# A change to a kernel

A Trainium2 kernel in raw Bass. Each change is traced through the code before it is run; then its result is given, and at the end why.

## The inputs

From the reference program:

~~~python
kernel_name = 'mk_early_fusion_d2_tok_img768_r4_c56a71'
~~~

The reference program's inputs, by name, type and shape:

~~~text
x: float32 [32, 12, 224, 224]
txt: float32 [32, 77, 192]
L0_tok_channel_weights: float32 [12, 192]
L0_attn_Wqkv: float32 [576, 192]
L0_attn_Wproj: float32 [192, 192]
L0_attn_bproj: float32 [192]
L0_attn_s_q: float32 []
L0_attn_s_k: float32 []
L0_attn_s_v: float32 []
L0_attn_s_attn: float32 []
L0_attn_s_after: float32 []
L0_ffn_g1: float32 [192]
L0_ffn_b1: float32 [192]
L0_ffn_g2: float32 [192]
L0_ffn_b2: float32 [192]
L0_ffn_Wr: float32 [192]
L0_ffn_br: float32 []
L0_ffn_Wq: float32 [192, 192]
L0_ffn_bq: float32 [192]
L0_ffn_Wk: float32 [192, 192]
L0_ffn_bk: float32 [192]
L0_ffn_Wv: float32 [192, 192]
L0_ffn_bv: float32 [192]
L0_ffn_Wo: float32 [192, 192]
L0_ffn_bo: float32 [192]
L0_ffn_Wm: float32 [192, 192]
L0_ffn_bm: float32 [192]
L0_ffn_W1: float32 [192, 768]
L0_ffn_bf1: float32 [768]
L0_ffn_W2: float32 [768, 192]
L0_ffn_bf2: float32 [192]
L1_attn_qkv_w: float32 [576, 192]
L1_attn_qkv_b: float32 [576]
L1_attn_qkv_B: float32 [576, 192]
L1_attn_proj_w: float32 [192, 192]
L1_attn_proj_b: float32 [192]
L1_attn_proj_B: float32 [192, 192]
L1_ffn_shared_gate: float32 [192, 384]
L1_ffn_shared_up: float32 [192, 384]
L1_ffn_shared_down: float32 [384, 192]
L1_ffn_routed_gate: float32 [3, 192, 384]
L1_ffn_routed_up: float32 [3, 192, 384]
L1_ffn_routed_down: float32 [3, 384, 192]
L1_ffn_router_w: float32 [192, 3]
L1_ffn_routing_bias: float32 [3]
~~~

## The kernel

This version passes the check below. Parts that the changes do not touch are left out, as marked.

~~~python
from contextlib import ExitStack
import numpy as np
import concourse.bass as bass
from concourse import mybir
F32 = mybir.dt.float32
BF16 = mybir.dt.bfloat16
ALU = mybir.AluOpType
ACT = mybir.ActivationFunctionType
AX = mybir.AxisListType
BATCH, CH, IMG, PATCH, D, TXT = 32, 12, 224, 16, 192, 77
GRID = IMG // PATCH
IMG_TOK = GRID * GRID
T = IMG_TOK + TXT
NC_ = 3
TC = T // NC_
KC = 96
NK = D // KC
H, HD = 12, 16
HK = KC // HD
HP = 32
NG = 3
CUT = 137
W2C = T + CUT
MIX = 64
SEL = 41
F0, F1, NEXP = 768, 384, 4
EPS = 1e-5
MAGIC = 12582912.0
OFF = 128.0
HALF_ROWS = PATCH // 2
XP = 112
XG = CH * GRID * 2 // XP
TAIL = IMG_TOK - 2 * TC
Q_PARTS = (0, 0, 1, 0, 2, 1)
K_PARTS = (0, 1, 0, 2, 0, 1)
SROWS = HD * len(Q_PARTS)
STACK_DMAS = 16 * 2 * len(Q_PARTS)
def attend(k):
    m = 4 * (k - 1)
    return (f"a0.{k} " + (f"pv.{k - 2} " if k > 1 else "") + f"mx.{m} mx.{m + 1} cl.{k - 1} mx.{m + 2} mx.{m + 3} "
            + (f"og.{(k - 5) // 4} " if k in (5, 9) else ""))
TURN = (f"""
dy.0 cw pd fd tok ey.3 n4s ez.3 ey.4 n4n n4f n0s ez.4 n0n ey.5 ez.5 qk1.0 n0f qk1.1 qk0.0 qk0.1 v0 v2 ey.6 vs ez.6
dy.1 a0.0 {"".join(attend(k) for k in range(1, 10))} a0.10 pv.8 cl.9 mt a0.11 pv.9 ey.7 cl.10 pv.10 cl.11 pv.11 ez.7
ey.8 og.2 ez.8 pr0 n1s dy.2 n1n a2.0 a2.1 n2n pw.0 a2.2 pw.1 a2.3 pw.2 a2.4 pw.3 os.0 pool.0 n2f gate rta k1 a2.5 pw.4
a2.6 pk0 gt pk1 rtb s1.0 s1.1 v1 pw.5 ob.0 t1.0 t1.1 pool.1 a2.7 pw.6 c1 a2.8 ct pw.7 os.1 wo pool.2 a2.9 mg n3s pw.8
a2.10 a2.11 pw.9 pw.10 n3n ob.1 pw.11 n3f os.2 ey.9 ey.10 ez.9 ob.2 ey.11 ez.10 f0.0 ez.11 f0.1 pr1 f0.2 n5s n5n dy.3
n5f rtr ex.0 ex.1 em.0 ex.2 em.1 em.2
""").split()
LAYER0 = set("pool tok n0s n0n n0f qk0 v0 vs a0 cl pv og pr0 n1s n1n n2n n2f gate k1 v1 rta rtb pk0 gt pk1 s1 t1 c1 ct "
             "wo mg n3s n3n n3f pd f0".split())
OTHERS = {"ey", "ez", "dy", "cw"}
def part_of(wanted):
    return [x for x in TURN if wanted(x.split(".")[0])]
FIRST = ["first.0", "first.1", "first.2"] + part_of(lambda x: x in LAYER0)
SECOND = part_of(lambda x: x not in OTHERS)
LAST = part_of(lambda x: x not in LAYER0)
REST = part_of(lambda x: x in OTHERS)
def pair_of(name, k):
    return "AB"[(k + (name in ("a0", "cl"))) % 2]
def areas(stage):
    name, _, k = stage.partition(".")
    if name in ("a0", "a2", "qk0", "qk1", "s1", "f0", "ex", "ey", "t1"):
        return [pair_of(name, int(k))]
    if name in ("pv", "pw"):
        return [] if int(k) % 4 != 3 else ["M" if name == "pv" else "N"]
    return {"tok": ["M"], "n0f": ["M"], "v0": ["M"], "vs": ["M"], "pr0": ["M"], "n2f": ["M"], "gate": ["M"],
            "k1": ["A"], "v1": ["M"], "rta": ["A", "M"], "rtb": ["M"], "pk0": ["M"], "gt": ["B"], "pk1": ["M"],
            "c1": ["M"], "ct": ["M"], "wo": ["M"], "mg": ["M", "A"], "n3f": ["M"], "fd": ["M"],
            "n4f": ["N"], "mx": ["N"], "v2": ["N"], "mt": ["N"], "ob": ["N"], "pr1": ["N"], "n5f": ["N"], "rtr": ["N"],
            "dy": ["N"]}.get(name, [])
def count(stages, area):
    return sum(areas(x).count(area) for x in stages)
VECTOR_STEPS, POOL_STEPS, CONSTS = 45, 7, 27
def early_fusion(nc, ins, out):
    pooled_dram = nc.dram_tensor("pooled_dram", (BATCH, CH, GRID, 2, GRID), F32).ap()
    ctx = ExitStack()
    with ctx:
        def sb(name, shape, dt=F32):
            return ctx.enter_context(nc.sbuf_tensor(name, shape, dt))
        def within(base, at, shape, dt=F32):
            size = int(np.prod(shape[1:])) * mybir.dt.size(dt) // 4
            assert int(np.prod(shape[1:])) * mybir.dt.size(dt) % 4 == 0 and at + size <= base.shape[1], shape
            view = base[0:shape[0], at:at + size].bitcast(dt)
            names = "abcd"[:len(shape) - 1]
            return view.rearrange(f"p ({' '.join(names)}) -> p {' '.join(names)}",
                                  **dict(zip(names[1:], shape[2:]))) if len(shape) > 2 else view
        def sem(name):
            return ctx.enter_context(nc.semaphore(name))
        area = {x: ctx.enter_context(nc.psum_tensor(f"area_{x.lower()}", [128, 2, 512], F32)) for x in "ABMN"}
        A, B, M, N = (area[x] for x in "ABMN")
        def by_token(x, width=D):
            return area[x][0:TC, :, :].rearrange("p b (h n) -> p (b h) n", h=2)[:, 0:NC_, 0:width]
        def by_channel(x, n=T):
            return area[x][0:KC, :, 0:n]
        ident = sb("ident", [128, 128])
        ones = sb("ones", [128, 128])
        ones_b = sb("ones_b", [128, 1], BF16)
        minus_half = sb("minus_half", [128, NC_])
        ranks = sb("ranks", [128, SEL])
        earlier = sb("earlier", [TC, NC_, T], BF16)
        sum_row = sb("sum_row", [128, 128])
        head_mask = sb("head_mask", [KC, HK])
        scal = sb("scal", [128, 16])
        cw = sb("cw", [CH, D])
        w_qk0 = sb("w_qk0", [KC, NK, 2 * D])
        w_v0 = sb("w_v0", [KC, NK, D])
        w_p0 = sb("w_p0", [128, 3, NG, D], BF16)
        rows = sb("rows", [TC, 10, D])
        bproj0, g1, b1, bv0, bo, g2, b2, bf2, bv1, bproj1 = [rows[:, i, :] for i in range(10)]
        w_r = sb("w_r", [KC, NK])
        w_f = sb("w_f", [KC, NK, 5, D])
        W_Q, W_K, W_V, W_O, W_M = range(5)
# ... lines 114 to 124 left out
        b_router = sb("b_router", [TC, 3])
        img = sb("img", [XP, XG, HALF_ROWS * IMG])
        part = sb("part", [XP, XG, GRID])
        scratch0 = sb("scratch0", [128, F0 // 128 * T])
        halves = sb("halves", [CH, GRID, 2, GRID])
        pooled = sb("pooled", [CH, IMG_TOK])
        h0 = sb("h0", [TC, NC_, D])
# ... lines 132 to 178 left out
        hb1 = sb("hb1", [TC, NC_, D])
        scratch2 = sb("scratch2", [128, NC_ * D])
        xn1 = within(scratch2, 0, [TC, NC_, D])
        oS = within(scratch2, 0, [128, T])
        rec2 = within(scratch2, T, [128, T])
        xT1 = sb("xT1", [KC, NK, T])
        xT2 = sb("xT2", [KC, NK, T])
        stats1 = sb("stats1", [TC, NC_, 6])
        mv1 = sb("mv1", [TC, NC_, 2])
        rstd1 = sb("rstd1", [TC, NC_])
        hid1 = sb("hid1", [128, 6, T])
        q1s = sb("q1s", [SROWS + 2, H, T], BF16)
        k1s = sb("k1s", [SROWS + 2, H, T], BF16)
        v2 = sb("v2", [KC, NC_, H, HP])
        mx = sb("mx", [TC, H * NC_])
        mrow = sb("mrow", [H, 2, T], BF16)
        pT_both = sb("pT_both", [KC, 2 * 2 * W2C])
        pT = [within(pT_both, i * 2 * W2C, [KC, 2, W2C]) for i in range(2)]
        x32 = within(pT_both, 0, [KC, 2, NK, T])
        oN = sb("oN", [128, NG, T])
        sg = sb("sg", [128, 2, T])
        lg = sb("lg", [TC, NC_, 3])
        er = sb("er", [TC, NC_, 3])
        pr = sb("pr", [TC, NC_, 3])
        cmp_ = sb("cmp", [TC, NC_, 6])
        cwt = sb("cwt", [TC, NC_, 3])
        tot = sb("tot", [TC, NC_])
        outb = sb("outb", [TC, NC_, D])
        full = {a: sem(f"{a.lower()}_full") for a in area}
        taken = {a: sem(f"{a.lower()}_taken") for a in area}
        vector_step, pool_step, waits_apart = sem("vector_step"), sem("pool_step"), sem("waits_apart")
        weights_in, zeroed, consts_ready, weights_ready = (sem(x) for x in (
            "weights_in", "zeroed", "consts_ready", "weights_ready"))
        image_in = [sem(f"image_in{i}") for i in range(XG)]
        text_in, halves_out, halves_in, out_done = sem("text_in"), sem("halves_out"), sem("halves_in"), sem("out_done")
        q0_in, k0_in, stack_in, mrow_in = sem("q0_in"), sem("k0_in"), sem("stack_in"), sem("mrow_in")
        part_ready = sem("part_ready")
        stats_ready, rstd_ready, xn_ready = ([sem(f"{x}{l}") for l in range(2)]
                                             for x in ("stats_ready", "rstd_ready", "xn_ready"))
        clamped, pv0_used, pv2_used, o0_ready, oN_ready, silu_ready = (sem(x) for x in (
            "clamped", "pv0_used", "pv2_used", "o0_ready", "oN_ready", "silu_ready"))
        smx_ready = sem("smx_ready")
        x32_ready, parts_ready = sem("x32_ready"), sem("parts_ready")
        (pooled_ready, hb0_ready, q0_ready, k0_ready, v0_ready, vsum_ready, spread_ready, mean_ready,
         pick_ready, qblk_ready, hs_ready, res0_ready, h_ready, hb1_ready, mrow_ready, lg_ready, er_ready,
         out_ready) = (sem(x) for x in (
             "pooled_ready hb0_ready q0_ready k0_ready v0_ready vsum_ready spread_ready mean_ready "
             "pick_ready qblk_ready hs_ready res0_ready h_ready hb1_ready mrow_ready lg_ready er_ready "
             "out_ready").split())
        S_Q, S_K, S_V, S_ATT, S_AFT, BR, R_Q, R_K, R_V, C_P, C_O, N_BR, TMP, NOTE = range(14)
        def col(c, n=128):
            return scal[0:n, c:c + 1]
        loads = []
        def load(dst, src):
            loads.append((dst, src))
        for c, name in ((S_Q, "s_q"), (S_K, "s_k"), (S_V, "s_v"), (S_ATT, "s_attn"), (S_AFT, "s_after")):
            load(col(c), ins[f"L0_attn_{name}"].partition_broadcast(128))
        load(col(BR), ins["L0_ffn_br"].partition_broadcast(128))
        load(cw[:, :], ins["L0_tok_channel_weights"])
        def chan(a):
            return a.rearrange("(k p) n -> p k n", p=KC)
        load(w_qk0[:, :, :], chan(ins["L0_attn_Wqkv"][:, 0:2 * D]))
        load(w_qk1[:, :, :], chan(ins["L1_attn_qkv_w"][:, 0:2 * D]))
        load(w_v0[:, :, :], chan(ins["L0_attn_Wqkv"][:, 2 * D:3 * D]))
        load(w_v1[:, :, :], chan(ins["L1_attn_qkv_w"][:, 2 * D:3 * D]))
        for dst, name in ((w_p0f, "L0_attn_Wproj"), (w_p1, "L1_attn_proj_w")):
            wp = ins[name].rearrange("(g j d) n -> j d g n", g=NG, d=HD)
            for j in range(4):
                load(dst[HP * j:HP * j + HD, :, :], wp[j])
        for i, name in enumerate(("L0_attn_bproj", "L0_ffn_g1", "L0_ffn_b1", "L0_ffn_bv", "L0_ffn_bo", "L0_ffn_g2",
                                  "L0_ffn_b2", "L0_ffn_bf2", None, "L1_attn_proj_b")):
            src = ins[name] if name else ins["L1_attn_qkv_b"][2 * D:3 * D]
            load(rows[:, i, :], src.partition_broadcast(TC))
        load(w_r[:, :], ins["L0_ffn_Wr"].rearrange("(k p) -> p k", p=KC))
# ... lines 253 to 265 left out
        for e in range(NEXP):
            load(w_dn[:, e, :, :], (ins["L1_ffn_routed_down"][e - 1] if e else ins["L1_ffn_shared_down"]).rearrange(
                "(c p) n -> p c n", p=128))
        load(w_router[:, :, :], chan(ins["L1_ffn_router_w"]))
        load(b_router[:, :], ins["L1_ffn_routing_bias"].partition_broadcast(TC))
        load(ao[MIX + 1:MIX + 2, :], ins["L0_ffn_bm"].rearrange("(a n) -> a n", a=1))
        img_dram = ins["x"].rearrange("b c (i r) w -> b (c i r w)", r=PATCH).rearrange(
            "b (g p n) -> b p g n", g=XG, p=XP)
        half_dram = pooled_dram.rearrange("b c i a j -> b (c i a j)").rearrange(
            "b (g p n) -> b p g n", g=XG, p=XP)
        class Turn:
            def __init__(self, eng, stages, it=None):
                self.eng, self.stages = eng, stages
                in_loop = self.in_loop = stages is TURN and not isinstance(it, int)
                it = {id(FIRST): -1, id(SECOND): 0, id(LAST): BATCH - 1, id(REST): BATCH}.get(id(stages), it)
                def value(x):
                    return eng.snap(x) if in_loop else x
                self.it = it
                self.n0, self.n1 = (0 if stages is FIRST else it + 1), it
                self.n2 = it - 1
                self.done0, self.done1, self.done2 = value(self.n0 + 1), value(it + 1), it
                self.base = {x: self.before(it, lambda part: count(part, x), value) for x in area}
            def before(self, it, amount, value=lambda x: x):
                if self.stages is FIRST:
                    return 0
                if self.stages is SECOND:
                    return amount(FIRST)
                if self.stages is REST:
                    return amount(FIRST) + amount(SECOND) + (BATCH - 2) * amount(TURN) + amount(LAST)
                return value(it * amount(TURN) + (amount(FIRST) + amount(SECOND) - amount(TURN)))
            def at(self, x, stage, k=0):
                i = self.stages.index(stage)
                return self.base[x] + (count(self.stages[:i], x) + k)
            def begin(self, x, stage, k=0, lag=0):
                self.eng.wait_ge(taken[x], self.at(x, stage, k) + (1 - lag))
            def begin_bank(self, x, stage):
                i = self.stages.index(stage)
                last = [s_ for s_ in self.stages[:i] if x in areas(s_)][-1]
                self.begin(x, stage, lag=int(last.split(".")[0] == stage.split(".")[0]))
            def await_full(self, x, stage, k=0):
                self.eng.wait_ge(full[x], self.at(x, stage, k) + 1)
            def await_taken(self, x, stage, k=0):
                self.eng.wait_ge(taken[x], self.at(x, stage, k) + 2)
        def apart(eng):
            eng.sem_inc(waits_apart, 1)
        def go(eng, programs):
            programs(Turn(eng, FIRST))
            programs(Turn(eng, SECOND))
            with eng.Fori(1, BATCH - 2) as it:
                programs(Turn(eng, TURN, it))
            programs(Turn(eng, TURN, BATCH - 2))
            programs(Turn(eng, LAST))
            programs(Turn(eng, REST))
        def steps_before(t, eng, steps_of):
            return t.before(t.it, lambda part: steps_of[id(part)],
                            eng.snap if t.in_loop else (lambda x: x))
        block = ctx.enter_context(nc.Block())
        @block.sync
        def _(sp):
            sp.wait_ge(zeroed, 4)
            with nc.allow_non_contiguous_dma(reason="vectors onto partitions, once"):
                for dst, src in loads:
                    sp.dma_start(dst, src).then_inc(weights_in, 16)
            for p_ in range(XG):
                sp.dma_start(img[:, p_, :], img_dram[0, :, p_, :]).then_inc(image_in[p_], 16)
            sp.dma_start(h0[TAIL:TC, 2, :], ins["txt"][0]).then_inc(text_in, 16)
            def program(t, more):
                n0, n1 = t.n0, t.n1
                for stage in t.stages:
                    name, _, k = stage.partition(".")
                    k = int(k or 0)
                    if name == "first" or name == "pool" and more:
                        m = 0 if name == "first" else n0 + 1
                        sp.wait_ge(part_ready, m * XG + (k + 1))
                        if more > 1:
                            sp.dma_start(img[:, k, :], img_dram[m + 1, :, k, :]).then_inc(image_in[k], 16)
                        if k == XG - 1:
                            sp.dma_start(half_dram[m], part[:, :, :]).then_inc(halves_out, 16)
                            sp.wait_ge(halves_out, m * 16 + 16)
                            sp.dma_start(halves[:, :, :, :], pooled_dram[m]).then_inc(halves_in, 16)
# ... lines 346 to 353 left out
                    elif name == "mt":
                        sp.wait_ge(mrow_ready, t.done1)
                        for i in range(2):
                            sp.dma_start(q1s[SROWS + i:SROWS + i + 1, :, :], mrow[:, i, :]).then_inc(mrow_in, 16)
                    elif name == "fd" and t.stages is not LAST:
                        sp.wait_ge(res0_ready, t.done1)
                        sp.dma_start(h0[TAIL:TC, 2, :], ins["txt"][n0]).then_inc(text_in, 16)
                    elif stage == "dy.3":
                        sp.wait_ge(out_ready, t.done2)
# ... lines 363 to 365 left out
            with sp.Fori(1, BATCH - 3) as it:
                program(Turn(sp, TURN, it), 2)
            program(Turn(sp, TURN, BATCH - 3), 1)
            program(Turn(sp, TURN, BATCH - 2), 0)
            program(Turn(sp, LAST), 0)
            program(Turn(sp, REST), 0)
            sp.wait_ge(out_done, 16 * BATCH + 1)
        @block.gpsimd
        def _(pool):
# ... lines 375 to 378 left out
            def const(ins_):
                nonlocal n
                n += 1
                ins_.then_inc(consts_ready, 1)
                pool.wait_ge(consts_ready, n)
            const(g.memset(pick[:, :, :], 0.0))
            const(g.memset(ident[:, :], 0.0))
# ... lines 386 to 398 left out
            const(g.affine_select(out=head_mask[:, :], in_=head_mask[:, :], compare_op=ALU.is_ge, fill=0.0,
                                  base=HD - 1, pattern=[[HD, HK]], channel_multiplier=-1))
            const(g.memset(sum_row[:, :], 0.0))
            view = sum_row[:, :].rearrange("p (j n) -> p j n", n=HP)
            const(g.affine_select(out=view, in_=view, compare_op=ALU.not_equal, fill=1.0, base=-HD,
                                  pattern=[[-HP, 4], [0, HP]], channel_multiplier=1))
            for t_ in (v0[:, :, :, :], v1[:, :, :, :], v2[:, :, :, :], p1T[:, :, :], pq[0][:, :, :], pq[1][:, :, :],
                       pT[0][:, :, :], pT[1][:, :, :]):
                const(g.memset(t_, 0.0))
            const(g.memset(v1[0:TC, :, :, HD:HD + 1], 1.0))
            const(g.memset(v2[0:TC, :, :, HD:HD + 1], 1.0))
            for t_ in (q0s, k0s):
                const(g.memset(t_[:, :, :], 0.0))
            const(g.memset(k1s[SROWS:SROWS + 2, :, :], 1.0))
            assert n == CONSTS, n
            pool.wait_ge(weights_in, 16 * len(loads))
            steps = [0]
            steps_of = {id(TURN): POOL_STEPS}
            def program(t):
                base_step = steps_before(t, pool, steps_of)
                steps[0] = 0
                def link(ins_):
                    steps[0] += 1
                    ins_.then_inc(pool_step, 1)
                    pool.wait_ge(pool_step, base_step + steps[0])
                def inv_std(layer, k):
                    norms = (4, 2)[layer]
                    mv, rstd = ((mv0, rstd0), (mv1, rstd1))[layer]
                    pool.wait_ge(stats_ready[layer], (t.n0, t.n1)[layer] * norms + (k + 1))
                    apart(pool)
                    link(g.tensor_scalar(rstd[:, :], mv[:, :, 1], EPS, None, ALU.add))
                    g.tensor_tensor(rstd[:, :], rstd[:, :], minus_half[0:TC, :], ALU.pow).then_inc(rstd_ready[layer], 1)
                def add_row(dst, src, row):
                    return g.tensor_tensor(dst[:, :, :], src[:, :, :],
                                           row.unsqueeze(1).to_broadcast([TC, NC_, D]), ALU.add)
                for stage in t.stages:
                    if stage == "n0s":
                        inv_std(0, 0)
                        add_row(hb0, h0, bproj0).then_inc(hb0_ready, 1)
                    elif stage == "n1s":
                        inv_std(0, 1)
                    elif stage == "n1n":
                        inv_std(0, 2)
                    elif stage == "n3s":
                        inv_std(0, 3)
                        link(g.tensor_tensor(hb0[:, :, :], h0[:, :, :], hs[:, :, :], ALU.add))
                        add_row(hb0, hb0, bf2).then_inc(res0_ready, 1)
                    elif stage == "n4s":
                        inv_std(1, 0)
                        add_row(hb1, h1, bproj1).then_inc(hb1_ready, 1)
                    elif stage == "n5s":
                        inv_std(1, 1)
                assert t.stages is not TURN or steps[0] == POOL_STEPS, steps
                steps_of[id(t.stages)] = steps[0]
            go(pool, program)
        @block.scalar
        def _(act):
            a = nc.scalar
            act.wait_ge(consts_ready, CONSTS)
            act.wait_ge(weights_ready, 1)
            def program(t):
                for stage in t.stages:
                    name, _, k = stage.partition(".")
                    k = int(k or 0)
                    x = pair_of(name, k)
                    if name == "tok":
                        if t.stages is not FIRST:
                            act.wait_ge(res0_ready, t.done1)
                        t.await_full("M", stage)
                        a.copy(h0[:, 0:2, :], by_token("M")[:, 0:2, :])
                        a.copy(h0[0:TAIL, 2, :], by_token("M")[0:TAIL, 2, :]).then_inc(taken["M"], 1)
                    elif name in ("n0f", "n2f", "n3f"):
                        t.await_full("M", stage)
                        a.copy(xT0[:, :, :], by_channel("M")).then_inc(taken["M"], 1)
                    elif name in ("n4f", "n5f"):
                        t.await_full("N", stage)
                        a.copy((xT1 if name == "n4f" else xT2)[:, :, :], by_channel("N")).then_inc(taken["N"], 1)
                    elif name == "a0":
                        t.await_full(x, stage)
                        if t.stages is not FIRST or k >= 2:
                            act.wait_ge(clamped, t.n0 * H + (k - 1))
                        a.activation(pa[k % 2][0:TC, :, :], area[x][0:TC, :, 0:W2C], ACT.Copy, bias=OFF,
                                     scale=col(C_P, TC)).then_inc(taken[x], 1)
                    elif name == "gate":
                        t.await_full("M", stage)
                        a.activation(e_s[:, :], M[0:TC, 0, 0:NC_], ACT.Exp, bias=col(N_BR, TC),
                                     scale=-1.0).then_inc(taken["M"], 1)
                    elif name == "k1":
                        t.await_full("A", stage)
# ... lines 488 to 499 left out
                    elif name == "s1":
                        act.wait_ge(smx_ready, t.n0 * 2 + (k + 1))
                        for i in range(2):
                            last = a.activation(p1[:, 2 * k + i, :], area[x][0:3 * SEL, i, 0:T], ACT.Exp,
                                                bias=smx[:, 2 * k + i:2 * k + i + 1], scale=HD ** -0.5)
                        last.then_inc(taken[x], 1)
                    elif name == "t1":
                        t.await_full(x, stage)
                        n_ = 2 - k
                        a.copy(p1T[0:TC, 2 * k:2 * k + n_, :], area[x][0:TC, 0:n_, 0:4 * 3 * SEL]).then_inc(taken[x], 1)
                    elif name == "ct":
                        t.await_full("M", stage)
# ... lines 512 to 546 left out
        def _(dve):
            v = nc.vector
            dve.wait_ge(weights_in, 16 * len(loads))
            dve.wait_ge(consts_ready, CONSTS)
            for x in area:
                dve.sem_inc(taken[x], 1)
            dve.sem_inc(out_done, 1)
            dve.sem_inc(pv2_used, 2)
            setup = [0]
            def once(ins_):
                setup[0] += 1
                ins_.then_inc(vector_step, 1)
                dve.wait_ge(vector_step, setup[0])
            for dst, src in ((R_Q, S_Q), (R_K, S_K), (R_V, S_V)):
                once(v.reciprocal(col(dst), col(src)))
# ... lines 562 to 574 left out
            v.tensor_copy(col(NOTE), col(TMP)).then_inc(weights_ready, 1)
            steps = [0]
            steps_of = {id(TURN): VECTOR_STEPS}
            def program(t):
                n0, n1 = t.n0, t.n1
                base_step = steps_before(t, dve, steps_of)
                steps[0] = setup[0]
                def link(ins_):
                    steps[0] += 1
                    ins_.then_inc(vector_step, 1)
                    dve.wait_ge(vector_step, base_step + steps[0])
                def stats(layer, src):
                    st, mv = ((stats0, mv0), (stats1, mv1))[layer]
                    for c in range(NC_):
                        last = v.bn_stats(st[:, c, :], src[:, c, :])
                    link(last)
                    apart(dve)
                    for c in range(NC_):
                        last = v.bn_aggr(mv[:, c, :], st[:, c, :])
                    last.then_inc(stats_ready[layer], 1)
                def normal(layer, k, src, dst, gain=None, shift=None):
                    mv, rstd = ((mv0, rstd0), (mv1, rstd1))[layer]
                    dve.wait_ge(rstd_ready[layer], (n0, n1)[layer] * (4, 2)[layer] + (k + 1))
                    for c in range(NC_):
                        last = v.tensor_scalar(dst[:, c, :], src[:, c, :], mv[:, c, 0:1], rstd[:, c:c + 1],
                                               ALU.subtract, ALU.mult)
                    if gain is not None:
                        link(last)
                        link(v.tensor_tensor(dst[:, :, :], dst[:, :, :], gain.unsqueeze(1).to_broadcast([TC, NC_, D]),
                                             ALU.mult))
                        last = v.tensor_tensor(dst[:, :, :], dst[:, :, :],
                                               shift.unsqueeze(1).to_broadcast([TC, NC_, D]), ALU.add)
                    return last
                for stage in t.stages:
                    name, _, k = stage.partition(".")
                    k = int(k or 0)
                    x = pair_of(name, k)
                    if name == "first" or name == "pool" and (t.in_loop or t.stages is not TURN):
                        dve.wait_ge(image_in[k], 16 if name == "first" else n0 * 16 + 32)
                        v.tensor_reduce(part[:, k, :], img[:, k, :].rearrange("p (r j w) -> p j r w", r=HALF_ROWS, j=GRID),
                                        AX.XY, ALU.add).then_inc(part_ready, 1)
                    elif name == "pd":
                        dve.wait_ge(halves_in, n0 * 16 + 16)
                        v.tensor_tensor(pooled[:, :].rearrange("p (i j) -> p i j", i=GRID), halves[:, :, 0, :],
                                        halves[:, :, 1, :], ALU.add).then_inc(pooled_ready, 1)
                    elif name == "n0s":
                        dve.wait_ge(text_in, n0 * 16 + 16)
                        t.await_taken("M", "tok")
                        stats(0, h0)
                    elif name == "n0n":
                        normal(0, 0, h0, xn0).then_inc(xn_ready[0], 1)
                    elif name == "qk0":
                        t.await_full(x, stage)
                        v.tensor_scalar(t32[:, :, :], by_channel(x), col((R_Q, R_K)[k], KC), MAGIC, ALU.mult,
                                        ALU.add).then_inc(taken[x], 1)
                        t.await_taken(x, stage)
                        link(v.tensor_scalar(r16[:, :, :], t32[:, :, :], MAGIC, -4.0, ALU.subtract, ALU.max))
                        v.tensor_scalar(qk0[:, k, :, :], r16[:, :, :], 3.0, None, ALU.min)\
                            .then_inc((q0_ready, k0_ready)[k], 1)
                    elif name == "v0":
                        t.await_full("M", stage)
                        v.tensor_scalar(y[:, :, :], by_token("M"), col(R_V, TC), MAGIC, ALU.mult, ALU.add)\
                            .then_inc(taken["M"], 1)
                        t.await_taken("M", stage)
                        link(v.tensor_scalar(y[:, :, :], y[:, :, :], MAGIC, -4.0, ALU.subtract, ALU.max))
                        v.tensor_scalar(v0[0:TC, :, :, 0:HD].rearrange("p c h d -> p (c h) d"),
                                        y[:, :, :].rearrange("p c (h d) -> p (c h) d", d=HD), 3.0, None,
                                        ALU.min).then_inc(v0_ready, 1)
                    elif name == "vs":
                        t.await_full("M", stage)
                        v.tensor_scalar(vsum[:, :], M[:, 0, 0:NG], OFF, None, ALU.mult).then_inc(taken["M"], 1)
                    elif name == "cl":
                        t.await_taken(x, f"a0.{k}")
                        if t.stages is not FIRST or k >= 2:
                            dve.wait_ge(pv0_used, n0 * H + (k - 1))
                        v.tensor_scalar(pq[k % 2][0:TC, :, :], pa[k % 2][0:TC, :, :], OFF, OFF + 7.0, ALU.max,
                                        ALU.min).then_inc(clamped, 1)
                    elif name == "og":
# ... lines 653 to 655 left out
                        t.await_taken("M", f"pv.{4 * k + 3}")
                        link(v.tensor_scalar(o32[:, :], o32[:, :], MAGIC, MAGIC, ALU.add, ALU.subtract))
                        v.tensor_scalar(o0[:, k, :], o32[:, :], -4.0, 3.0, ALU.max, ALU.min).then_inc(o0_ready, 1)
                    elif name == "pr0":
                        t.await_full("M", stage)
                        dve.wait_ge(hb0_ready, t.done0)
                        v.scalar_tensor_tensor(h0[:, :, :], by_token("M"), col(S_AFT, TC), hb0[:, :, :], ALU.mult,
                                               ALU.add).then_inc(taken["M"], 1)
                    elif name == "n1s":
                        t.await_taken("M", "pr0")
# ... lines 666 to 671 left out
                    elif name == "v1":
                        t.await_full("M", stage)
                        for c in range(NC_):
                            last = v.tensor_tensor(v1[0:TC, c, :, 0:HD],
                                                   by_token("M")[:, c, :].rearrange("p (h d) -> p h d", d=HD),
                                                   bv0.rearrange("p (h d) -> p h d", d=HD), ALU.add)
                        last.then_inc(taken["M"], 1)
                    elif name == "gate":
                        t.await_taken("M", stage)
                        link(v.tensor_scalar(score[:, :], e_s[:, :], 1.0, None, ALU.add))
                        link(v.reciprocal(score[:, :], score[:, :]))
                        v.tensor_copy(score_b[:, :, :], score[:, :].unsqueeze(2).to_broadcast([TC, NC_, TC]))\
                            .then_inc(spread_ready, 1)
                    elif name == "rta":
# ... lines 686 to 688 left out
                        for c in range(NC_):
                            link(v.scalar_tensor_tensor(ties[:, :], score_row[:, :], score[:, c:c + 1],
                                                        earlier[:, c, :], ALU.is_equal, ALU.mult))
                            link(v.scalar_tensor_tensor(ties[:, :], score_row[:, :], score[:, c:c + 1], ties[:, :],
                                                        ALU.is_lt, ALU.add, accum_out=rank[:, c:c + 1]))
                        for c in range(NC_):
                            v.tensor_scalar(pick[:, c, 0:SEL], ranks[0:TC, :], rank[:, c:c + 1], None, ALU.is_equal)
# ... lines 696 to 700 left out
                        t.await_taken("M", stage)
                        link(v.tensor_scalar(mean_s[:, 2:3], mean_s[:, 2:3], 1e-6, None, ALU.add))
                        link(v.reciprocal(mean_s[:, 3:4], mean_s[:, 2:3]))
                        v.tensor_scalar(mean_s[:, 0:2], mean_s[:, 0:2], mean_s[:, 3:4], None, ALU.mult)\
                            .then_inc(mean_ready, 1)
                    elif name == "pk1":
                        t.await_full("M", stage)
                        v.tensor_tensor(qsel[:, :, :], by_channel("M", SEL),
                                        b_qk[:, 0, :].unsqueeze(2).to_broadcast([KC, NK, SEL]), ALU.add)\
                            .then_inc(taken["M"], 1)
                        t.await_taken("M", stage)
# ... lines 712 to 716 left out
                    elif name == "s1":
                        t.await_full(x, stage)
                        at = slice(2 * k, 2 * k + 2)
                        link(v.tensor_reduce(smx[:, at], area[x][0:3 * SEL, :, 0:T], AX.X, ALU.max))
                        v.tensor_scalar(smx[:, at], smx[:, at], -HD ** -0.5, None, ALU.mult).then_inc(smx_ready, 1)
                    elif name == "c1":
# ... lines 723 to 728 left out
                    elif name == "wo":
                        t.await_full("M", stage)
                        v.tensor_tensor(ao[0:SEL, :], M[0:SEL, 0, 0:D], bo[0:SEL, :], ALU.add).then_inc(taken["M"], 1)
                    elif name == "mg":
                        t.await_full("M", stage)
                        v.tensor_tensor(hs[:, :, :], by_token("M"), y[:, :, :], ALU.add).then_inc(taken["M"], 1)
                        t.await_taken("M", stage)
                        t.await_full("A", stage)
                        for c in range(NC_):
                            last = v.scalar_tensor_tensor(hs[:, c, :], by_token("A")[:, c, :], unpicked[:, c:c + 1],
                                                          hs[:, c, :], ALU.mult, ALU.add)
                        last.then_inc(taken["A"], 1)
                    elif name == "n3s":
# ... lines 742 to 745 left out
                    elif name == "fd":
                        t.await_full("M", stage)
                        dve.wait_ge(res0_ready, t.done1)
                        v.tensor_tensor(h1[:, :, :], by_token("M"), hb0[:, :, :], ALU.add).then_inc(taken["M"], 1)
                        t.await_taken("M", stage)
                    elif name == "n4s":
# ... lines 752 to 754 left out
                    elif name == "qk1":
                        dve.wait_ge(x32_ready, n1 * 2 + (k + 1))
                        t.await_taken(x, stage)
                        link(v.tensor_tensor(x32[:, k, :, :], x32[:, k, :, :], parts[:, k, 0, :, :], ALU.subtract))
# ... lines 759 to 761 left out
                    elif name == "v2":
                        t.await_full("N", stage)
                        for c in range(NC_):
                            last = v.tensor_tensor(v2[0:TC, c, :, 0:HD],
                                                   by_token("N")[:, c, :].rearrange("p (h d) -> p h d", d=HD),
                                                   bv1.rearrange("p (h d) -> p h d", d=HD), ALU.add)
                        last.then_inc(taken["N"], 1)
                    elif name == "mx":
                        t.await_full("N", stage)
                        v.tensor_reduce(mx[:, k:k + 1], N[0:TC, k % 2, 0:T], AX.X, ALU.max)\
                            .then_inc(taken["N"], 1)
                    elif name == "mt":
# ... lines 774 to 784 left out
                    elif name == "pr1":
                        t.await_full("N", stage)
                        dve.wait_ge(hb1_ready, t.done1)
                        v.tensor_tensor(h1[:, :, :], by_token("N"), hb1[:, :, :], ALU.add).then_inc(taken["N"], 1)
                    elif name == "n5s":
                        t.await_taken("N", "pr1")
# ... lines 791 to 793 left out
                    elif name == "rtr":
                        t.await_full("N", stage)
                        v.tensor_tensor(lg[:, :, :], N[0:TC, 0, 0:9].rearrange("p (c e) -> p c e", e=3),
                                        b_router[:, :].unsqueeze(1).to_broadcast([TC, NC_, 3]), ALU.add)\
                            .then_inc(taken["N"], 1)
                        t.await_taken("N", stage)
                        v.tensor_copy(col(NOTE), col(TMP)).then_inc(lg_ready, 1)
                    elif name == "cw":
                        dve.wait_ge(er_ready, t.done2)
                        link(v.tensor_scalar(pr[:, :, :], er[:, :, :], 1.0, None, ALU.add))
                        link(v.reciprocal(pr[:, :, :], pr[:, :, :]))
# ... lines 805 to 818 left out
                    elif name in ("em", "ez"):
                        dve.wait_ge(silu_ready, (n1 if name == "em" else t.n2) * (3 * NEXP) + (k + 1))
                        v.tensor_tensor(hid1[:, k % 6, :], sg[:, k % 2, :], area[x][:, 1, 0:T], ALU.mult)\
                            .then_inc(taken[x], 1)
                    elif name == "dy":
                        t.await_full("N", stage)
                        if k == 0:
                            dve.wait_ge(out_done, t.n2 * 16 + 1)
                            v.tensor_tensor(outb[:, :, :], by_token("N"), h1[:, :, :], ALU.add).then_inc(taken["N"], 1)
                        else:
                            for c in range(NC_):
# ... lines 830 to 839 left out
        def _(pe):
            mm, turn_ = nc.tensor.matmul, nc.tensor.transpose
            pe.wait_ge(consts_ready, CONSTS)
            pe.wait_ge(weights_in, 16 * len(loads))
            pe.wait_ge(weights_ready, 1)
            def program(t):
                n0, n1 = t.n0, t.n1
                def flip(x, src, n=TC, chunks=NC_):
                    apart(pe)
                    for kc in range(NK):
                        for c in range(chunks):
                            last = turn_(area[x][0:KC, kc, c * n:(c + 1) * n],
                                         src[:, c, kc * KC:(kc + 1) * KC] if chunks > 1
                                         else src[:, kc * KC:(kc + 1) * KC], ident[0:n, 0:n])
                    last.then_inc(full[x], 1)
                def channels(x, w, rhs, n=T, rows_=KC):
                    for j in range(2):
                        for kc in range(NK):
                            last = mm(area[x][0:rows_, j, 0:n], w(j, kc), rhs[:, kc, 0:n], start=(kc == 0),
                                      stop=(kc == NK - 1))
                    last.then_inc(full[x], 1)
                def tokens(x, lhs, w):
                    for c in range(NC_):
                        for i, w_ in enumerate(w):
                            last = mm(by_token(x)[:, c, :], lhs(i, c), w_, start=(i == 0), stop=(i == len(w) - 1))
                    last.then_inc(full[x], 1)
                def chunk(xT):
                    return lambda i, c: xT[:, i, c * TC:(c + 1) * TC]
                def scores(x, lhs, rhs, hh):
                    for c, bank, at, q in ((0, 0, 0, slice(0, T)), (1, 1, 0, slice(0, T)), (2, 0, T, slice(0, CUT)),
                                           (2, 1, T, slice(T - CUT, T))):
                        last = mm(area[x][0:TC, bank, at:at + q.stop - q.start], lhs[:, hh, c * TC:(c + 1) * TC],
                                  rhs[:, hh, q], start=True, stop=True)
                    last.then_inc(full[x], 1)
                def weigh(x, bank, j, v_, p_):
                    o_ = area[x][HP * j:HP * j + HP, bank, :]
                    mm(o_[:, 0:T], v_[:, 0, :], p_[:, 0, 0:T], start=True, stop=False)
                    mm(o_[:, 0:T], v_[:, 1, :], p_[:, 1, 0:T], start=False, stop=False)
                    mm(o_[:, 0:CUT], v_[:, 2, :], p_[:, 0, T:W2C], start=False, stop=False)
                    return mm(o_[:, CUT:T], v_[:, 2, :], p_[:, 1, 2 * CUT:W2C], start=False, stop=True)
                for stage in t.stages:
# ... lines 881 to 891 left out
                    elif name in ("n0f", "n2f", "n3f"):
                        pe.wait_ge(xn_ready[0], n0 * 3 + ("n0f", "n2f", "n3f").index(name) + 1)
                        t.begin("M", stage)
                        flip("M", xn0)
# ... lines 896 to 911 left out
                    elif name == "a0":
                        if k == 0:
                            pe.wait_ge(q0_in, n0 * 16 + 16)
                            pe.wait_ge(k0_in, n0 * 16 + 16)
                        t.begin(x, stage)
                        scores(x, k0s, q0s, k)
                    elif name == "pv":
                        if k % 4 == 0:
                            t.begin("M", stage, lag=(1 if k else 0))
                        pe.wait_ge(clamped, n0 * H + (k + 1))
                        weigh("M", k // 4 % 2, k % 4, v0[:, :, k, :], pq[k % 2]).then_inc(pv0_used, 1)
                        if k % 4 == 3:
                            mm(M[0:1, k // 4 % 2, T:T + 1], ones_b[:, :], ones_b[:, :], start=True,
                               stop=True).then_inc(full["M"], 1)
                    elif name == "pr0":
                        pe.wait_ge(o0_ready, n0 * NG + NG)
                        t.begin("M", stage)
                        tokens("M", lambda i, c: o0[:, i % NG, c * TC:(c + 1) * TC],
# ... lines 930 to 1110 left out
_TRANSPOSED = ("L0_attn_Wqkv", "L0_attn_Wproj", "L1_attn_qkv_w", "L1_attn_proj_w")
_BY_CHANNEL = ("L0_attn_Wqkv", "L1_attn_qkv_w", "L1_attn_qkv_b")
_UNREAD = ("L1_attn_qkv_B", "L1_attn_proj_B")
def kernel(**inputs):
# ... lines 1115 to 1118 left out
    for name, value in inputs.items():
# ... lines 1120 to 1130 left out
        args[name] = nc.dram_tensor(f"in_{name}", a.shape, mybir.dt.from_np(a.dtype), kind="ExternalInput").ap()
    out = nc.dram_tensor("out_0", (BATCH, T, D), F32, kind="ExternalOutput").ap()
# ... lines 1133 to 1136 left out
~~~

## The check

Each version is built for the chip and then run in the instruction-level simulator with its race detector on. The run must end, and the outputs must be finite and agree with the reference within bounds. A version can fail by a data race, a semaphore race, a deadlock, NaN or inf, wrong values, a read of memory that it has not written, or a refusal by the build. The simulator fills memory that was never written with NaN and refuses most reads of bytes that still belong to an earlier tile.

## Change 1, to the kernel above

~~~diff
--- before.py
+++ after.py
@@ -72,6 +72,7 @@
 def count(stages, area):
     return sum(areas(x).count(area) for x in stages)
 VECTOR_STEPS, POOL_STEPS, CONSTS = 45, 7, 27
+FOLDS = 6
 def early_fusion(nc, ins, out):
     pooled_dram = nc.dram_tensor("pooled_dram", (BATCH, CH, GRID, 2, GRID), F32).ap()
     ctx = ExitStack()
@@ -212,7 +213,7 @@
         image_in = [sem(f"image_in{i}") for i in range(XG)]
         text_in, halves_out, halves_in, out_done = sem("text_in"), sem("halves_out"), sem("halves_in"), sem("out_done")
         q0_in, k0_in, stack_in, mrow_in = sem("q0_in"), sem("k0_in"), sem("stack_in"), sem("mrow_in")
-        part_ready = sem("part_ready")
+        part_ready, folded = sem("part_ready"), sem("folded")
         stats_ready, rstd_ready, xn_ready = ([sem(f"{x}{l}") for l in range(2)]
                                              for x in ("stats_ready", "rstd_ready", "xn_ready"))
         clamped, pv0_used, pv2_used, o0_ready, oN_ready, silu_ready = (sem(x) for x in (
@@ -432,7 +433,25 @@
                     return g.tensor_tensor(dst[:, :, :], src[:, :, :],
                                            row.unsqueeze(1).to_broadcast([TC, NC_, D]), ALU.add)
                 for stage in t.stages:
-                    if stage == "n0s":
+                    name, _, k = stage.partition(".")
+                    k = int(k or 0)
+                    if name == "first" or name == "pool" and (t.in_loop or t.stages is not TURN):
+                        pool.wait_ge(image_in[k], 16 if name == "first" else t.n0 * 16 + 32)
+                        apart(pool)
+                        m = 0 if name == "first" else t.n0 + 1
+                        done = [0]
+                        def fold(out_, one, two):
+                            done[0] += 1
+                            g.tensor_tensor(out_, one, two, ALU.add).then_inc(folded, 1)
+                            pool.wait_ge(folded, m * (XG * FOLDS) + (k * FOLDS + done[0]))
+                            apart(pool)
+                        for n_ in (4 * IMG, 2 * IMG, IMG):
+                            fold(img[:, k, 0:n_], img[:, k, 0:n_], img[:, k, n_:2 * n_])
+                        cells = img[:, k, 0:IMG].rearrange("p (j w) -> p j w", w=PATCH)
+                        for n_ in (8, 4, 2):
+                            fold(cells[:, :, 0:n_], cells[:, :, 0:n_], cells[:, :, n_:2 * n_])
+                        g.tensor_tensor(part[:, k, :], cells[:, :, 0], cells[:, :, 1], ALU.add).then_inc(part_ready, 1)
+                    elif stage == "n0s":
                         inv_std(0, 0)
                         add_row(hb0, h0, bproj0).then_inc(hb0_ready, 1)
                     elif stage == "n1s":
@@ -609,11 +628,7 @@
                     name, _, k = stage.partition(".")
                     k = int(k or 0)
                     x = pair_of(name, k)
-                    if name == "first" or name == "pool" and (t.in_loop or t.stages is not TURN):
-                        dve.wait_ge(image_in[k], 16 if name == "first" else n0 * 16 + 32)
-                        v.tensor_reduce(part[:, k, :], img[:, k, :].rearrange("p (r j w) -> p j r w", r=HALF_ROWS, j=GRID),
-                                        AX.XY, ALU.add).then_inc(part_ready, 1)
-                    elif name == "pd":
+                    if name == "pd":
                         dve.wait_ge(halves_in, n0 * 16 + 16)
                         v.tensor_tensor(pooled[:, :].rearrange("p (i j) -> p i j", i=GRID), halves[:, :, 0, :],
                                         halves[:, :, 1, :], ALU.add).then_inc(pooled_ready, 1)
~~~

### Trace

1. Hunks in order.
- `FOLDS = 6` is a new constant.
- A semaphore `folded` is added beside `part_ready`.
- In the gpsimd program, `first.k` and `pool.k` now run a wait on `image_in[k]`, six in-place adds on `img[:, k, :]`, and a seventh add into `part[:, k, :]` that raises `part_ready`. The old `if stage == "n0s"` becomes `elif`.
- In the vector program, the `tensor_reduce` from `img` to `part` goes, with its wait on `image_in[k]`.

2. Arithmetic and shapes. `img` is [112, XG, 8*224] with XG = 12*14*2/112 = 3, so a row holds 1792 elements. The first trip has n_ = 896: columns 0:896 plus 896:1792, which is rows 0-3 plus rows 4-7. Then 448 adds 0:448 and 448:896, and 224 adds 0:224 and 224:448. Columns 0:224 now hold the sum of eight rows. `cells` views them as [112, 14, 16]. Widths 8, 4 and 2 leave two partial sums in each cell, and the last add takes `cells[:, :, 0]` and `cells[:, :, 1]`. Output [112, 14] matches `part[:, k, :]`. These are the same 8 by 16 sums as the old XY reduction, only in another fp32 order. Could that order flip one of the later roundings through MAGIC? Values differ by a few ulp at most; a flip needs a value lying on a tie. This stays a small residual risk, not a visible error.

3. Operand legality. All operands are fp32 in SBUF on partitions 0-111, and none is in PSUM, which the Trainium skill says GpSimd cannot touch. The output coincides exactly with the first input; the second input is disjoint from it (0:8 against 8:16, and so on). Each lane works on its own partition, so no data cross between Q7 cores.

4. Is each fold ordered with the next? Fold d reads what fold d-1 wrote. `g.tensor_tensor(...).then_inc(folded, 1)` is followed by `pool.wait_ge(folded, m * (XG * FOLDS) + (k * FOLDS + done[0]))`. For m = 0, k = 0 the targets are 1..6; k = 1 gives 7..12; k = 2 gives 13..18. FIRST's pool stages have n0 = 0, m = 1, targets 19..36. SECOND has n0 = 1, m = 2, targets 37..54. The loop at it = 1 has n0 = 2, m = 3, from 55. At it = 15, m = 17: 307..324. The last trip, it = 29, has m = 31: 559..576. Each target equals the increments issued so far, so no wait can pass early or starve. The seventh add follows the wait on fold six. There is only one incrementing engine.

5. Which turns run the block? The condition copies the vector one. FIRST and SECOND are not TURN; the loop has `in_loop`; the separate TURN at BATCH-2 is skipped; LAST and REST lack `pool`, since `pool` belongs to LAYER0 and not to OTHERS. Images 0..31 are each pooled once, and `part_ready` gets 3 per image. SP waits for `m * XG + (k + 1)`: 1, 2, 3, then 4 and up. The increments come in GpSimd's queue order, strict FIFO by the skill's PSUM page, and six completed waits lie between two of them.

6. The image buffer is now written by compute. Could the next load overwrite it while a fold runs? SP issues `img_dram[m + 1, ...]` only after `part_ready`, raised by the seventh add, which reads `cells` last. Folds one to six were awaited before it. In the other direction `image_in[k]` is 16 for m = 0 and n0*16+32 = 16m+16 afterwards; only one load per k is in flight, so the full count means that load has landed. No printed line other than the loads and the folds touches `img`; lines 132 to 178 are left out and could define views.

7. The removed vector block carried order of its own. Who protects `part` from being rewritten while the DMA of the previous image reads it? SP issues the next `img` load before `half_dram[m]`, so `image_in` alone does not cover this. Formerly the vector queue passed `dve.wait_ge(halves_in, n0 * 16 + 16)` in `pd` before the next `pool`. GpSimd has no such wait. Question: can GpSimd reach the seventh add of `pool.0` while the DMA of image n0 still reads `part`?

8. Test with FIRST. GpSimd runs `first.0..2`, then `n0s`, `n1s`, `n1n`, then `pool.0`. `n0s` calls `inv_std(0, 0)`, which waits `stats_ready[0] >= 1`. The vector engine raises that at its own `n0s`, after `pd` and its wait `halves_in >= 16`. SP issues the `halves` load only after `halves_out >= 16`, the completion of the read of `part`. The chain is DMA read, `halves_out`, SP, `halves_in`, vector, `stats_ready`, GpSimd. In SECOND, `pd` waits 32 and GpSimd waits `stats_ready[0] >= 5`; at it = 15, n0 = 16, `pd` waits 272 and GpSimd 65; at it = 29, n0 = 30, `pd` waits 496 and GpSimd 121. In TURN, `pd` precedes `n0s`, which precedes `pool.0`. The chain therefore closes in every turn for exactly image n0, the one before m.

9. Could the new wait on `image_in` block GpSimd in a cycle? At FIRST, image 0's loads are issued before SP's program, gated by `zeroed` and not by these stages. GpSimd passes `first.*`, SP sends `part`, the vector engine passes `pd`, and GpSimd meets `stats_ready`. At `pool.k` the load for m was issued by SP at the pooling stage of image m-1, already passed in this queue order. SP's later `fd` waits `res0_ready` from `n3s`, which follows `pool.2` on GpSimd in the previous turn. `n3s` needs vector statistics only, and the vector engine waits on nothing from `pool`. No cycle appears.

10. Counters and the builder's asserts. `fold` does not call `link`, so `steps` stays n0s 1, n1s 1, n1n 1, n3s 2, n4s 1, n5s 1 = 7 = POOL_STEPS. The removed reduction had no `link`, so VECTOR_STEPS holds. `waits_apart` gets more increments, but no printed line waits on it. The register form `m * 18 + c` has the shape SP uses in `m * XG + (k + 1)`. `name` and `k` are fresh in this loop; `g` is named in a left-out line and already used in `const(g.memset(...))`. No memory is added; one semaphore is.

11. Weighing. No fault was found. The riskiest new access is GpSimd's write of `part[:, 0, :]` for the next image against the store that reads it, closed by `pool.wait_ge(stats_ready[layer], ...)` in `n0s` behind `dve.wait_ge(halves_in, n0 * 16 + 16)`. What remains is the changed fp32 summation order and the unseen lines. The forecast is that it will pass.

Verdict before the run: it passes the check (chance of passing: 88 in 100).

### Result

The version passed the check. It also gave the right result on a Trainium2 chip.

## Why change 1 passed

A near version failed with a data race:

~~~text
RaceCondition: Single-core race (core 0)
READ(rstd1) without proper synchronization with prior op WRITE(rstd1) which is Pool instruction #1216, but this READ is only synchronized with Pool instructions through #1215.
Prior Instruction I-794 :  PL TensorScalarPtr out=[dt.float32@rstd1_set:[[3, 91], [1, 3]]] in=[dt.float32@mv1_set+1:[[6, 91], [2, 3]], 0.00001] op0=AluOpType.add reverse0=False op1=AluOpType.bypass reverse1=False apply_transpose=False is_tensor_scalar_addr=False is_scalar_tensor_tensor=False is_tensor_tensor_scan=False negate_second_output=False  update:S[pool_step]++1
[cut]
~~~

From that version to this one:

~~~diff
--- before.py
+++ after.py
@@ -72,5 +72,6 @@
 def count(stages, area):
     return sum(areas(x).count(area) for x in stages)
-VECTOR_STEPS, POOL_STEPS, CONSTS = 45, 25, 27
+VECTOR_STEPS, POOL_STEPS, CONSTS = 45, 7, 27
+FOLDS = 6
 def early_fusion(nc, ins, out):
     pooled_dram = nc.dram_tensor("pooled_dram", (BATCH, CH, GRID, 2, GRID), F32).ap()
@@ -213,5 +214,5 @@
         text_in, halves_out, halves_in, out_done = sem("text_in"), sem("halves_out"), sem("halves_in"), sem("out_done")
         q0_in, k0_in, stack_in, mrow_in = sem("q0_in"), sem("k0_in"), sem("stack_in"), sem("mrow_in")
-        part_ready = sem("part_ready")
+        part_ready, folded = sem("part_ready"), sem("folded")
         stats_ready, rstd_ready, xn_ready = ([sem(f"{x}{l}") for l in range(2)]
                                              for x in ("stats_ready", "rstd_ready", "xn_ready"))
@@ -438,11 +439,16 @@
                         pool.wait_ge(image_in[k], 16 if name == "first" else t.n0 * 16 + 32)
                         apart(pool)
-                        n_ = HALF_ROWS * IMG // 2
-                        while n_ >= IMG:
-                            link(g.tensor_tensor(img[:, k, 0:n_], img[:, k, 0:n_], img[:, k, n_:2 * n_], ALU.add))
-                            n_ //= 2
+                        m = 0 if name == "first" else t.n0 + 1
+                        done = [0]
+                        def fold(out_, one, two):
+                            done[0] += 1
+                            g.tensor_tensor(out_, one, two, ALU.add).then_inc(folded, 1)
+                            pool.wait_ge(folded, m * (XG * FOLDS) + (k * FOLDS + done[0]))
+                            apart(pool)
+                        for n_ in (4 * IMG, 2 * IMG, IMG):
+                            fold(img[:, k, 0:n_], img[:, k, 0:n_], img[:, k, n_:2 * n_])
                         cells = img[:, k, 0:IMG].rearrange("p (j w) -> p j w", w=PATCH)
                         for n_ in (8, 4, 2):
-                            link(g.tensor_tensor(cells[:, :, 0:n_], cells[:, :, 0:n_], cells[:, :, n_:2 * n_], ALU.add))
+                            fold(cells[:, :, 0:n_], cells[:, :, 0:n_], cells[:, :, n_:2 * n_])
                         g.tensor_tensor(part[:, k, :], cells[:, :, 0], cells[:, :, 1], ALU.add).then_inc(part_ready, 1)
                     elif stage == "n0s":
@@ -462,5 +468,5 @@
                     elif stage == "n5s":
                         inv_std(1, 1)
-                assert t.stages is not TURN or not t.in_loop or steps[0] == POOL_STEPS, steps
+                assert t.stages is not TURN or steps[0] == POOL_STEPS, steps
                 steps_of[id(t.stages)] = steps[0]
             go(pool, program)
~~~

The weakest point is the step count that `steps_before` extrapolates. `before` uses a single `amount(TURN)` for all turns, but the unrolled turn at `BATCH - 2` skips `pool`.

In the near version the eighteen folds went through `link`, giving 25 steps in a loop trip and 7 in the unrolled turn. `steps_of[id(t.stages)] = steps[0]` then replaced 25 by 7, and the near version's `not t.in_loop` clause exempted that turn from the assert. FIRST has 41 steps and SECOND 25. LAST's base therefore became 41 + 25 + 30·7 = 276, while 41 + 25 + 29·25 + 7 = 798 increments had already been issued. The wait after the first add in LAST asked for 277 and passed at once.

The message names that kind of write: the add into `rstd1`, raising `pool_step`. The reader is cut; likely it is the `ALU.pow` that follows.

Here the folds raise `folded` and wait for `m * (XG * FOLDS) + (k * FOLDS + done[0])`, counted by image. `link` has 7 steps in every full turn, so LAST's base is 5 + 7 + 29·7 + 7 = 222, the true count. The assert holds for the unrolled turn too.

The rule comes from the code; the message shows its breach. The near version on a chip: not run.

The trace in hindsight. The forecast was right. Step 10 decided it with "`fold` does not call `link`" and its sum of 7; step 4's targets up to 576 are right.

Step 9 is false where it says "the vector engine waits on nothing from `pool`". `pd` waits on `halves_in`, which is raised by a load that SP issues after a store that waits for `part_ready` from `pool.2` on GpSimd (from `first.2` for image 0). There is still no cycle, since that `pool.2` belongs to the previous turn, and `first.2` comes before every other stage of FIRST except `first.0` and `first.1`.

Step 11 ranked the write of `part` as the riskiest; the near failure lay in the step count. Step 2's "a few ulp at most" is not shown: sums of signed terms can cancel, and a flip needs a value near a tie, not on one. The pass shows only that the new summation order stayed within the check's bounds for these inputs. Step 10 on `g` and step 6 on views of `img` partly rest on left-out lines.

To carry over. When synchronised steps are added to a stage that some unrolled turns skip, recompute every base that multiplies one per-turn count, and give the conditional steps a counter indexed by the work item.
